# A change to a kernel

A Trainium2 kernel in raw Bass. Each change is traced through the code before it is run; then its result is given, and at the end why.

## The inputs

From the reference program:

~~~python
kernel_name = 'mk_conv_attn_hybrid_d2_conv_nhwc128_r4_824e5c'
~~~

The reference program's inputs, by name, type and shape:

~~~text
x: float32 [16, 16, 16, 32]
L0_conv_w_qkv: float32 [32, 384]
L0_conv_w_out: float32 [128, 32]
L0_conv_b_out: float32 [32]
L0_conv_g_ln: float32 [32]
L0_conv_b_ln: float32 [32]
L1_attn_Wq: float32 [32, 32]
L1_attn_Wk: float32 [32, 32]
L1_attn_Wv: float32 [32, 32]
L1_ffn_W: float32 [32, 32]
L1_ffn_V: float32 [32, 32]
L1_ffn_gamma: float32 [32]
L1_ffn_beta: float32 [32]
~~~

## The kernel

This version passes the check below. Parts that the changes do not touch are left out, as marked.

~~~python
from contextlib import ExitStack
import numpy as np
import concourse.bass as bass
from concourse import mybir
ALU = mybir.AluOpType
ACT = mybir.ActivationFunctionType
F32 = mybir.dt.float32
BF16 = mybir.dt.bfloat16
I32 = mybir.dt.int32
AX_X = mybir.AxisListType.X
P = 128
def conv_attn_rnn(nc, x, w_qkv, w_out, b_out, g_ln, b_ln, w_q, w_k, w_v, w_ffn, v_ffn, gamma, beta, out):
    B, HH, WW, C = x.shape
    T = HH * WW
    G = P // C
    R = B // G
    HALVES = T // P
    HEADS = w_out.shape[0] // C
    TW = HALVES * P
    RC = G * HALVES * C
    ATTN_SCALE = float(C) ** -0.5
    MASKED = -1e30
    EPS = 1e-5
    assert (P, G, R, HALVES, HEADS) == (128, 4, 4, 2, 4)
    STRIDE = 8
    CHUNKS = T // STRIDE
    WARM = 12
    LEAD = -(-WARM // STRIDE)
    STEPS = WARM + STRIDE
    AGREE = 2.0 ** -20
    with ExitStack() as ctx:
        def sb(name, shape, dt=F32):
            return ctx.enter_context(nc.sbuf_tensor(name, shape, dt))
        def sem(name):
            return ctx.enter_context(nc.semaphore(name))
        bank = [ctx.enter_context(nc.psum_tensor(f"bank{i}", [P, 512], F32)) for i in range(8)]
# ... lines 37 to 49 left out
        w_raw = sb("w_raw", [C, 3 * P + 5 * C + 2])
        small4 = sb("small4", [P, 5 * C + 2])
        gam4 = small4[:, 5 * C:5 * C + 1]
        bet4 = small4[:, 5 * C + 1:5 * C + 2]
        small_bd = sb("small_bd", [P, 5, G, C])
        wvT_bd = sb("wvT_bd", [P, P])
# ... lines 56 to 61 left out
        rep_id = sb("rep_id", [C, G, C])
        negid_b = sb("negid_b", [P, P], BF16)
        blockmask = sb("blockmask", [P, HEADS, C])
        groupavg = sb("groupavg", [P, G, C])
# ... lines 66 to 79 left out
        xb = sb("xb", [P, R, G * HALVES, C])
        qmax_b = sb("qmax_b", [P, R, HALVES, G, HEADS], BF16)
        kmax_b = sb("kmax_b", [P, R, G], BF16)
        qshift = sb("qshift", [P, R, P], BF16)
        kshift = sb("kshift", [P, R, P], BF16)
        eqk = sb("eqk", [P, R, G, 512])
        gram = sb("gram", [C + 1, R, G * P])
# ... lines 87 to 129 left out
        s_wsmall = sem("s_wsmall")
        s_rep = sem("s_rep")
        s_wqkv4 = sem("s_wqkv4")
        s_small4 = sem("s_small4")
        s_wout = sem("s_wout")
        s_lnp = sem("s_lnp")
# ... lines 136 to 145 left out
        s_xnk = sem("s_xnk")
        s_xn1 = sem("s_xn1")
        s_xb = sem("s_xb")
        s_wqkb = sem("s_wqkb")
        s_wprep = sem("s_wprep")
        s_wpe = sem("s_wpe")
        s_wev = sem("s_wev")
        s_maxA = sem("s_maxA")
        s_redA = sem("s_redA")
        s_negA = sem("s_negA")
        s_shA = sem("s_shA")
        s_qk = sem("s_qk")
        s_expA = sem("s_expA")
# ... lines 159 to 203 left out
        s_worst = sem("s_worst")
        s_votes = sem("s_votes")
        s_flag = sem("s_flag")
        s_mm = sem("s_mm")
        s_state = sem("s_state")
        s_kept = sem("s_kept")
        def batches(dram, r, h):
            rows = dram.rearrange("(g r) (h q) w c -> r h (q w) g c", g=G, h=HALVES)
            return rows[r, h]
        def place(s):
            at = (s - WARM) // STRIDE
            return (s - WARM) % STRIDE, at, max(0, -at)
        def step_by_step(engine):
            engine.wait_ge(s_flag, 1)
            return engine.If(engine.value_load(again[0:1, 0:1], min_val=0, max_val=P) > 0)
        xbank = [bank[4], bank[5], bank[6], bank[5]]
        assert R == 4
        block = ctx.enter_context(nc.Block())
        @block.sync
        def _(sp):
            def load(r):
                for h in range(HALVES):
                    sp.dma_start(x_tok[:, r, h], batches(x, r, h)).then_inc(s_x[r], 16)
            load(0)
            sp.dma_start(w_raw[:, 0:3 * P], w_qkv).then_inc(s_wraw, 16)
            load(1)
            load(2)
            sp.dma_start(wout_sb[:], w_out).then_inc(s_wout, 16)
            sp.dma_start(brow[C:C + 1, :], b_out.rearrange("(a c) -> a c", a=1)).then_inc(s_wout, 16)
            load(3)
            sp.dma_start(gln_bc[:], g_ln.partition_broadcast(P)).then_inc(s_lnp, 16)
            sp.dma_start(bln_bc[:], b_ln.partition_broadcast(P)).then_inc(s_lnp, 16)
            for n, w in enumerate((w_q, w_k, w_v, w_ffn, v_ffn)):
                sp.dma_start(w_raw[:, 3 * P + n * C:3 * P + (n + 1) * C], w).then_inc(s_wsmall, 16)
            for n, w in enumerate((gamma, beta)):
                at = 3 * P + 5 * C + n
                sp.dma_start(w_raw[:, at:at + 1], w.rearrange("(c a) -> c a", a=1)).then_inc(s_wsmall, 16)
            def store(time):
                for r in range(R):
                    sp.wait_ge(s_fin, time * R + r + 1)
                    for h in range(HALVES):
                        sp.dma_start(batches(out, r, h), out_tok[:, r, h]).then_inc(s_stored, 16)
            store(0)
            with step_by_step(sp):
                store(1)
                sp.wait_ge(s_stored, 2 * 16 * R * HALVES)
            sp.wait_ge(s_stored, 16 * R * HALVES)
        @block.gpsimd
        def _(pool):
            count = [0]
            def link(ins):
                count[0] += 1
                ins.then_inc(s_pool, 1)
                pool.wait_ge(s_pool, count[0])
            def select(t, op, fill, base, pattern, mult=1):
                return pool.affine_select(out=t, in_=t, compare_op=op, fill=fill, base=base,
                                          pattern=pattern, channel_multiplier=mult)
            link(pool.memset(ident[:], 0.0))
            select(ident[:], ALU.not_equal, 1.0, 0, [[-1, P]]).then_inc(s_ident, 1)
            link(pool.memset(rep_id[:], 0.0))
            select(rep_id[:], ALU.not_equal, 1.0, 0, [[0, G], [-1, C]]).then_inc(s_ident, 1)
            link(pool.memset(halfneg[:], -0.5))
            link(pool.memset(sel32[:], 0.0))
            def gn(r):
                pool.wait_ge(s_gnve, r + 1)
                pool.tensor_tensor(gn_rs[:, r:r + 1], gn_ve[:, r:r + 1], halfneg[:, 0:1], ALU.pow).then_inc(s_gnrs, 1)
            def gn_cast(r):
                pool.wait_ge(s_xnT, r + 1)
                pool.tensor_copy(xnT_b[:, r], xnT[:, r]).then_inc(s_xnTb, 1)
            gn(0)
            link(select(sel32[:], ALU.not_equal, 1.0, 0, [[-HEADS, 8], [-1, HEADS], [0, C]]))
            gn(1)
            link(pool.memset(sel4[:], 0.0))
            select(sel4[:], ALU.not_equal, 1.0, 0, [[-1, G], [0, P]]).then_inc(s_const, 1)
            gn(2)
            gn_cast(1)
            link(pool.memset(blockmask[:], 1.0))
            link(select(blockmask[:], ALU.is_ge, 0.0, 0, [[-C, HEADS], [0, C]]))
            select(blockmask[:], ALU.is_ge, 0.0, C - 1, [[C, HEADS], [0, C]], -1).then_inc(s_const, 1)
            gn(3)
            gn_cast(2)
            gn_cast(3)
            pool.wait_ge(s_lnp, 32)
            for r in range(R):
                pool.wait_ge(s_x[r], 16 * HALVES)
                pool.tensor_tensor(xb[:, r], x_tok[:, r].rearrange("p h g c -> p (h g) c"),
                                   bln_bc[:, None, :].broadcast_to([P, 8, C]), ALU.add).then_inc(s_xb, 1)
            link(pool.memset(sel8[:], 0.0))
            link(select(sel8[:], ALU.not_equal, 1.0, 0, [[-1, 8], [0, P]]))
# ... lines 293 to 295 left out
            link(select(mask_st[:], ALU.is_ge, MASKED, 0, [[1, P]], -1))
            link(pool.memset(groupavg[:], 0.0))
            for g in range(G - 1):
                link(select(groupavg[:], ALU.not_equal, 1.0 / G, -C * g, [[0, G], [-1, C]]))
            select(groupavg[:], ALU.not_equal, 1.0 / G, -C * (G - 1), [[0, G], [-1, C]]).then_inc(s_const, 1)
            def heads(r):
                pool.wait_ge(s_z4, G * (r + 1))
                link(pool.tensor_tensor(z4[:, r, :, 0:2 * C], z4[:, r, :, 0:2 * C], z4[:, r, :, 2 * C:4 * C], ALU.add))
                pool.tensor_tensor(z[:, r], z4[:, r, :, 0:C], z4[:, r, :, C:2 * C], ALU.add).then_inc(s_z, 1)
                pool.wait_ge(s_z, r + 1)
                pool.tensor_tensor(zg[:, r], z[:, r], gln_bc[:, None, :].broadcast_to([P, 8, C]),
                                   ALU.mult).then_inc(s_zg, 1)
            def power(n, r):
                pool.wait_ge(s_ve[n], r + 1)
                pool.tensor_tensor(ln_rs[:, n, r], ln_ve[:, n, r], halfneg[:], ALU.pow).then_inc(s_rs[n], 1)
            heads(0)
            power(0, 0)
            heads(1)
            power(1, 0)
            power(0, 1)
            heads(2)
            power(1, 1)
            power(0, 2)
            heads(3)
            power(1, 2)
            power(0, 3)
            power(1, 3)
            for r in range(R):
                power(2, r)
            pool.wait_ge(s_bnve, 1)
            pool.tensor_tensor(bn_sc[:, 1:2], bn_sc[:, 0:1], halfneg[:, 0:1], ALU.pow).then_inc(s_bnrs, 1)
            pool.memset(state[:, :, 0:STRIDE - 1], 0.0).then_inc(s_kept, 1)
            with step_by_step(pool):
                with pool.Fori(0, CHUNKS) as j:
                    pool.wait_ge(s_state, (j + 1) * STRIDE + 1)
                    pool.tensor_copy(ys[:, :, bass.ds(j, 1), :], state[:, :, None, :]).then_inc(s_kept, 1)
        @block.scalar
        def _(act):
            def evac(dst, src, ready, n, done):
                act.wait_ge(ready, n)
                act.copy(dst, src).then_inc(done, 1)
            evac(wqkv4[:], bank[0][:, 0:3 * P], s_rep, 1, s_wqkv4)
            for r in range(R):
                evac(xn1[:, r, :, :, 0:C], xbank[r][:, 0:256].rearrange("p (h g c) -> p h g c", h=2, g=G),
                     s_xnk, r + 1, s_xn1)
            evac(small4[:], bank[7][:, 0:5 * C + 2], s_rep, 2, s_small4)
            def exp_a(r):
                for g in range(G):
                    act.wait_ge(s_qk, r * G + g + 1)
                    act.activation(eqk[:, r, g], bank[g][:], ACT.Exp).then_inc(s_expA, 1)
            def square(n, src, r):
                act.wait_ge(s_sqin[n], r + 1)
                act.activation(sq[:, n, r], src[:, r], ACT.Square).then_inc(s_sq[n], 1)
            def square_z(r):
                act.wait_ge(s_z, r + 1)
                act.activation(sq[:, 0, r], z[:, r], ACT.Square).then_inc(s_sq[0], 1)
            def gram_out(r):
                evac(gram[:, r], bank[4][0:C + 1, :], s_gram, r + 1, s_gramS)
            def project(r):
                evac(tnT[:, r], bank[5][:, 0:TW], s_T, r + 1, s_tnT)
                evac(tnT_b[:, r], bank[5][:, 0:TW], s_T, r + 1, s_tnTb)
                evac(uT[:, r], bank[6][:, 0:TW], s_u, r + 1, s_uT)
                evac(uT_b[:, r], bank[6][:, 0:TW], s_u, r + 1, s_uTb)
                evac(v1[:, r, :, :, 0:C], bank[6][:, 256:512].rearrange("p (h g c) -> p h g c", h=2, g=G),
                     s_u, r + 1, s_v1)
            def values_out(r):
                evac(pvT[:, r], bank[7][:].rearrange("p (b t) -> p b t", b=2), s_pv, 2 * (r + 1), s_pvT)
            def exp_b(r):
                for g in range(G):
                    act.wait_ge(s_st, r * G + g + 1)
                    act.activation(probsT[:, r, g], bank[g][:, 0:3 * P], ACT.Exp).then_inc(s_expB, 1)
            def finish(r):
                evac(tn2T[:, r], bank[4][:, 0:TW], s_T2, r + 1, s_tn2T)
                evac(wxT[:, r], bank[4][:, 0:TW], s_wx, r + 1, s_wxS)
            def square_1(r):
                square(1, tc[:, 0], r)
            def square_2(r):
                square(2, tc[:, 1], r)
            exp_a(0)
            gram_out(0)
            for r in range(1, R):
                if r >= 2:
                    square_z(r - 2)
                exp_a(r)
                if r < R - 1:
                    gram_out(r)
                if r >= 2:
                    square_1(r - 2)
            project(0)
            gram_out(3)
            square_z(2)
            project(1)
            exp_b(0)
            square_z(3)
            square_1(2)
            project(2)
            square_1(3)
            exp_b(1)
            values_out(0)
            project(3)
            square_2(0)
            exp_b(2)
            values_out(1)
            finish(0)
            square_2(1)
            exp_b(3)
            values_out(2)
            finish(1)
            square_2(2)
            values_out(3)
            finish(2)
            square_2(3)
            act.activation(table_in[:], halfneg[:, 0:1], ACT.Sigmoid)
            finish(3)
            for s in range(STEPS):
                m, at, j0 = place(s)
                dst = warm[:, s, :, j0:] if s < WARM else ys[:, :, :, s - WARM]
                if s == 0:
                    act.wait_ge(s_rows, 2)
                    act.wait_ge(s_wxn, 1)
                    src = wxn[:, m, :, 0:CHUNKS - j0]
                else:
                    act.wait_ge(s_pre, s)
                    src = bank[s % 2][:, 0:R * CHUNKS].rearrange("p (r j) -> p r j", r=R)[:, :, j0:]
# ... lines 420 to 427 left out
        def _(dve):
            count = [0]
            def link(ins):
                count[0] += 1
                ins.then_inc(s_dve, 1)
                dve.wait_ge(s_dve, count[0])
            dve.memset(qshift[:], 0.0)
            dve.memset(kshift[:], 0.0)
            dve.memset(sshift[:], 0.0)
            dve.memset(ones_f[:], 1.0)
# ... lines 438 to 441 left out
            dve.tensor_copy(ident_b[:], ident[:])
            link(dve.tensor_scalar(negid_b[:], ident[:], -1.0, None, ALU.mult))
            def gn_stats_of(r):
                dve.wait_ge(s_xT, r + 1)
                link(dve.bn_stats(gn_stats[:, r], xbank[r][:, 0:TW]))
                link(dve.bn_aggr(gn_mv[:, r], gn_stats[:, r]))
                dve.tensor_scalar(gn_ve[:, r:r + 1], gn_mv[:, r, 1:2], EPS, None, ALU.add).then_inc(s_gnve, 1)
            def gn_apply(r):
                dve.wait_ge(s_gnrs, r + 1)
                dve.tensor_scalar(xnT[:, r], xbank[r][:, 0:TW], gn_mv[:, r, 0:1], gn_rs[:, r:r + 1],
                                  ALU.subtract, ALU.mult).then_inc(s_xnT, 1)
            def weights_1():
                dve.wait_ge(s_const, 2)
                dve.wait_ge(s_wout, 32)
                for b in range(G):
                    dve.tensor_copy(ctxo[:, b, :, P:P + HEADS],
                                    blockmask[:, :, 0:1].rearrange("p h o -> p o h").broadcast_to([P, G, HEADS]))
                link(dve.tensor_reduce(wout_sum[:], wout_sb[:], AX_X, ALU.add))
                link(dve.tensor_scalar(wout_sum[:], wout_sum[:], 1.0 / C, None, ALU.mult))
                link(dve.tensor_scalar(wout_c[:], wout_sb[:], wout_sum[:, 0:1], ATTN_SCALE, ALU.subtract, ALU.mult))
                dve.tensor_tensor(wout_bd[:], wout_c[:, None, :].broadcast_to([P, HEADS, C]), blockmask[:],
                                  ALU.mult).then_inc(s_wprep, 1)
                link(dve.tensor_reduce(bsum[C:C + 1, :], brow[C:C + 1, :], AX_X, ALU.add))
                link(dve.tensor_scalar(bsum[C:C + 1, :], bsum[C:C + 1, :], 1.0 / C, None, ALU.mult))
                dve.tensor_scalar(proj[C:C + 1, 0:C], brow[C:C + 1, :], bsum[C:C + 1, 0:1], None, ALU.subtract)
                dve.memset(proj[C:C + 1, P:P + 1], 1.0)
            def weights_2():
                dve.wait_ge(s_wpe, 1)
                dve.tensor_copy(wv_t[:], bank[7][:, 0:C]).then_inc(s_wev, 1)
            def weights_3():
                dve.wait_ge(s_wpe, 2)
                dve.tensor_copy(proj[0:C, 0:P], bank[7][0:C, 0:P]).then_inc(s_wev, 1)
            def weights_4():
                dve.wait_ge(s_small4, 1)
                dve.tensor_tensor(small_bd[:], small4[:, 0:5 * C].rearrange("p (n c) -> p n c", n=5)[:, :, None, :]
                                  .broadcast_to([P, 5, G, C]), blockmask[:, None].broadcast_to([P, 5, G, C]),
                                  ALU.mult).then_inc(s_wprep, 1)
            def weights_5():
                dve.wait_ge(s_wpe, 3)
                dve.tensor_scalar(score_bd[:], bank[7][:, 0:P], ATTN_SCALE, None, ALU.mult)
                dve.tensor_copy(wvT_bd[:], bank[7][:, P:2 * P])
                dve.tensor_copy(wT_bd[:], bank[7][:, 2 * P:3 * P])
                dve.tensor_copy(vT_bd[:], bank[7][:, 3 * P:4 * P]).then_inc(s_wev, 1)
                dve.memset(v1[:, :, :, :, C + 1:], 0.0)
                dve.memset(v1[:, :, :, :, C:C + 1], 1.0)
                dve.memset(warm[:, :, :, 0:LEAD], 0.0).then_inc(s_rows, 1)
            def max_a(r):
                for g in range(G):
                    dve.wait_ge(s_maxA, r * G + g + 1)
                    dve.tensor_reduce(qmax_b[:, r, :, g, :],
                                      bank[g][:, 0:256].rearrange("p (h e d) -> p h e d", h=2, d=C), AX_X, ALU.max)
                    dve.tensor_reduce(kmax_b[:, r, g:g + 1], bank[g][:, 256:512], AX_X, ALU.max).then_inc(s_redA, 1)
            def shift_a(r):
                dve.wait_ge(s_negA, r + 1)
                dve.tensor_copy(qshift[0:32, r], bank[5][0:32, 384:])
                dve.tensor_copy(kshift[0:G, r], bank[6][0:G, 384:]).then_inc(s_shA, 1)
            def contexts(r):
                m = [bank[5 + half][:, 0:272].rearrange("p (g n) -> p g n", g=2) for half in range(2)]
                for half in range(2):
                    dve.wait_ge(s_ctx, 2 * r + half + 1)
                    ins = dve.reciprocal(ksum_r[:, r, 2 * half:2 * half + 2], m[half][:, :, P])
                link(ins)
                for g in range(G):
                    ins = dve.scalar_tensor_tensor(
                        out=ctxo[:, r, g, 0:P], in0=m[g // 2][:, g % 2, 0:P], scalar=ksum_r[:, r, g:g + 1],
                        in1=blockmask[:].rearrange("p h c -> p (h c)"), op0=ALU.mult, op1=ALU.mult)
                    if g % 2:
                        ins.then_inc(s_ctxS, 1)
            def heads(r, gs):
                for g in gs:
                    dve.wait_ge(s_out, r * G + g + 1)
                    o = bank[(7, 4)[g % 2]][:, 0:264].rearrange("p (h n) -> p h n", h=2)
                    rq = qsum_r[:, r, g].rearrange("p (h e) -> p h e", h=2)
                    link(dve.reciprocal(rq, o[:, :, P:P + HEADS]))
                    dve.tensor_tensor(z4[:, r].rearrange("p (h g) (e c) -> p g h e c", h=2, e=HEADS)[:, g],
                                      o[:, :, 0:P].rearrange("p h (e c) -> p h e c", e=HEADS),
                                      rq[:, :, :, None].broadcast_to([P, 2, HEADS, C]), ALU.mult).then_inc(s_z4, 1)
            def bc(t):
                return t[:, :, None].broadcast_to([P, G * HALVES, C])
            def variance(n, r):
                dve.wait_ge(s_sq[n], r + 1)
                link(dve.tensor_reduce(ln_sum[:, n, r], sq[:, n, r], AX_X, ALU.add))
                dve.tensor_scalar(ln_ve[:, n, r], ln_sum[:, n, r], 1.0 / C, EPS, ALU.mult, ALU.add).then_inc(s_ve[n], 1)
            def center(n, src, r):
                link(dve.tensor_reduce(ln_mean[:, n, r], src[:, r], AX_X, ALU.add))
                link(dve.tensor_scalar(ln_mean[:, n, r], ln_mean[:, n, r], 1.0 / C, None, ALU.mult))
                dve.tensor_tensor(tc[:, n - 1, r], src[:, r], bc(ln_mean[:, n, r]), ALU.subtract).then_inc(s_sqin[n], 1)
            def normalize(n, r):
                dve.wait_ge(s_rs[n], r + 1)
                dve.tensor_tensor(tn[:, n - 1, r].rearrange("p h g c -> p (h g) c"), tc[:, n - 1, r],
                                  bc(ln_rs[:, n, r]), ALU.mult).then_inc(s_tn[n - 1], 1)
            def gain(r):
                dve.wait_ge(s_rs[0], r + 1)
                dve.wait_ge(s_zg, r + 1)
                link(dve.tensor_tensor(zg[:, r], zg[:, r], bc(ln_rs[:, 0, r]), ALU.mult))
                dve.wait_ge(s_xb, r + 1)
                link(dve.tensor_tensor(t1[:, r], zg[:, r], xb[:, r], ALU.add))
                center(1, t1, r)
            def max_b(r):
                for g in range(G):
                    dve.wait_ge(s_maxB, r * G + g + 1)
                    dve.tensor_reduce(smax_b[:, r, 0, g:g + 1], bank[g][:, 0:P], AX_X, ALU.max)
                    dve.tensor_reduce(smax_b[:, r, 1, g:g + 1], bank[g][:, P:3 * P], AX_X, ALU.max).then_inc(s_redB, 1)
            def shift_b(r):
                dve.wait_ge(s_negB, r + 1)
                dve.tensor_copy(sshift[0:8, r], bank[5][0:8, 0:P]).then_inc(s_shB, 1)
            def attend(r):
                dve.wait_ge(s_pvk, r + 1)
                pv = bank[7][:].rearrange("p (k n) -> p k n", n=2 * C)
                link(dve.reciprocal(psum_r[:, r], pv[:, :, C]))
                dve.tensor_tensor(attn[:, r], pv[:, :, 0:C], bc(psum_r[:, r]), ALU.mult).then_inc(s_attn, 1)
                dve.wait_ge(s_attn, r + 1)
                link(dve.tensor_tensor(t2[:, r], attn[:, r], t1[:, r], ALU.add))
                center(2, t2, r)
            def wx_stats(r):
                dve.wait_ge(s_wxS, r + 1)
                link(dve.bn_stats(bn_stats[:, r], wxT[:, r]))
            gn_stats_of(0)
            dve.wait_ge(s_wqkv4, 1)
            dve.tensor_copy(wqk4_b[:], wqkv4[:, 0:2 * P]).then_inc(s_wqkb, 1)
            gn_apply(0)
            dve.wait_ge(s_xnT, 1)
            dve.tensor_copy(xnT_b[:, 0], xnT[:, 0]).then_inc(s_xnTb, 1)
            gn_stats_of(1)
            gn_apply(1)
            gn_stats_of(2)
            max_a(0)
            gn_apply(2)
            shift_a(0)
            weights_2()
            gn_stats_of(3)
            weights_1()
            gn_apply(3)
            weights_3()
            weights_4()
            weights_5()
            for r in range(R):
                if r >= 3:
                    normalize(1, r - 3)
                if r >= 2:
                    variance(0, r - 2)
                if r >= 1:
                    heads(r - 1, (0, 1))
                if r + 1 < R:
                    max_a(r + 1)
                    shift_a(r + 1)
                else:
                    gain(r - 2)
                if r >= 1:
                    heads(r - 1, (2, 3))
                if r >= 2 and r + 1 == R:
                    variance(1, r - 2)
                contexts(r)
                if r >= 2 and r + 1 < R:
                    gain(r - 2)
                    variance(1, r - 2)
            normalize(1, 1)
            variance(0, 2)
            max_b(0)
            heads(3, (0, 1))
            shift_b(0)
            heads(3, (2, 3))
            gain(2)
            variance(1, 2)
            normalize(1, 2)
            max_b(1)
            shift_b(1)
            variance(0, 3)
            gain(3)
            variance(1, 3)
            normalize(1, 3)
            for r in range(R):
                if r + 2 < R:
                    max_b(r + 2)
                    shift_b(r + 2)
                attend(r)
                variance(2, r)
                normalize(2, r)
                if r >= 1:
                    wx_stats(r - 1)
            wx_stats(R - 1)
            link(dve.bn_aggr(bn_mv[:], bn_stats[:].rearrange("p r n -> p (r n)")))
            link(dve.tensor_copy(bn_in[:, 0:1], bn_mv[:, 0:1]))
# ... lines 625 to 639 left out
            def residual(time):
                for r in range(R):
                    dve.wait_ge(s_yT, time * R + r + 1)
                    dve.tensor_tensor(
                        out_tok[:, r].rearrange("p h g c -> p (h g c)"), bank[4 + r][:, 0:TW],
                        t2[:, r].rearrange("p k c -> p (k c)"), ALU.add).then_inc(s_fin, 1)
            dve.memset(state[:, :, STRIDE - 1:], 0.0).then_inc(s_state, 1)
            residual(0)
            link(dve.tensor_tensor(diff[:], warm[:, WARM - 1, :, 1:], ys[:, :, 0:CHUNKS - 1, STRIDE - 1], ALU.subtract))
            link(dve.tensor_tensor(diff[:], diff[:], diff[:], ALU.mult))
            link(dve.tensor_reduce(worst[:, 0:1], diff[:].rearrange("p r j -> p (r j)"), AX_X, ALU.max))
            dve.tensor_scalar(worst[:, 1:2], worst[:, 0:1], AGREE ** 2, None, ALU.is_gt).then_inc(s_worst, 1)
            dve.wait_ge(s_votes, 1)
            dve.tensor_copy(again[:], bank[0][0:1, 0:1]).then_inc(s_flag, 1)
            with step_by_step(dve):
                dve.wait_ge(s_stored, 16 * R * HALVES)
                residual(1)
        @block.tensor
        def _(pe):
            def rows(t, g):
                return t[C * g:C * (g + 1)]
            rep = rep_id[:].rearrange("p g c -> p (g c)")
            def x_in(r):
                pe.wait_ge(s_x[r], 16 * HALVES)
                for h in range(HALVES):
                    ins = pe.transpose(xbank[r][:, h * P:(h + 1) * P], x_tok[:, r, h].rearrange("p g c -> p (g c)"),
                                       ident[:])
                ins.then_inc(s_xT, 1)
            def x_back(r):
                pe.wait_ge(s_xnT, r + 1)
                for h in range(HALVES):
                    ins = pe.transpose(xbank[r][:, h * P:(h + 1) * P], xnT[:, r, h * P:(h + 1) * P], ident[:])
                ins.then_inc(s_xnk, 1)
            def value_weights():
                pe.transpose(bank[7][:, 0:C], wqkv4[0:C, 2 * P:3 * P], ident[0:C, 0:C]).then_inc(s_wpe, 1)
            def projection():
                pe.wait_ge(s_wev, 1)
                pe.wait_ge(s_wprep, 1)
                pe.matmul(bank[7][0:C, 0:P], wv_t[:], wout_bd[:].rearrange("p h c -> p (h c)"),
                          start=True, stop=True).then_inc(s_wpe, 1)
            def small_rows():
                pe.wait_ge(s_wsmall, 16 * 7)
                pe.wait_ge(s_wev, 2)
                pe.matmul(bank[7][:, 0:5 * C + 2], rep, w_raw[:, 3 * P:], start=True, stop=True).then_inc(s_rep, 1)
            def small_blocks():
                pe.wait_ge(s_wprep, 2)
                bd = [small_bd[:, n].rearrange("p g c -> p (g c)") for n in range(5)]
                pe.matmul(bank[7][:, 0:P], bd[0], bd[1], start=True, stop=True)
                for n in range(3):
                    ins = pe.transpose(bank[7][:, (n + 1) * P:(n + 2) * P], bd[2 + n], ident[:])
                ins.then_inc(s_wpe, 1)
            def max_a(r):
                if r == 0:
                    pe.wait_ge(s_wqkb, 1)
                pe.wait_ge(s_xnTb, r + 1)
                for h in range(HALVES):
                    for g in range(G):
                        if r and h == 0:
                            pe.wait_ge(s_expA, (r - 1) * G + g + 1)
                        pe.matmul(bank[g][:, h * P:(h + 1) * P], rows(xnT_b, g)[:, r, h * P:(h + 1) * P],
                                  rows(wqk4_b, g)[:, 0:P], start=True, stop=True)
                for g in range(G):
                    pe.matmul(bank[g][:, 256:512], rows(wqk4_b, g)[:, P:2 * P], rows(xnT_b, g)[:, r, :],
                              start=True, stop=True).then_inc(s_maxA, 1)
            def neg_a(r):
                if r == 0:
                    pe.wait_ge(s_xn1, 3)
                pe.wait_ge(s_redA, G * (r + 1))
                pe.matmul(bank[5][0:32, 384:], qmax_b[:, r].rearrange("p h g e -> p (h g e)"), negid_b[:],
                          start=True, stop=True)
                pe.matmul(bank[6][0:G, 384:], kmax_b[:, r], negid_b[:], start=True, stop=True).then_inc(s_negA, 1)
            def queries(r):
                for g in range(G):
                    pe.wait_ge(s_redA, r * G + g + 1)
                    pe.matmul(bank[g][:, 0:256], rows(wqkv4, g)[:, 0:P], rows(xnT, g)[:, r, :],
                              start=True, stop=True)
            def keys(r, h):
                for g in range(G):
                    pe.matmul(bank[g][:, 256 + h * P:256 + (h + 1) * P], rows(xnT, g)[:, r, h * P:(h + 1) * P],
                              rows(wqkv4, g)[:, P:2 * P], start=False, stop=True, skip_group_check=True)
            def shifts_a(r):
                pe.wait_ge(s_shA, r + 1)
                if r == 0:
                    pe.wait_ge(s_const, 1)
                for g in range(G):
                    for h in range(HALVES):
                        pe.matmul(bank[g][:, h * P:(h + 1) * P], sel32[:, h * G + g, :], qshift[:, r],
                                  start=False, stop=True, skip_group_check=True)
                    for h in range(HALVES):
                        ins = pe.matmul(bank[g][:, 256 + h * P:256 + (h + 1) * P], sel4[:, g, :], kshift[:, r],
                                        start=False, stop=True, skip_group_check=True)
                    ins.then_inc(s_qk, 1)
            def grams(r):
                if r:
                    pe.wait_ge(s_z4, G * (r - 1) + 2 if r + 1 < R else G * r)
                for g in range(G):
                    pe.wait_ge(s_expA, r * G + g + 1)
                    for h in range(HALVES):
                        ins = pe.matmul(bank[4][0:C + 1, g * P:(g + 1) * P], xn1[:, r, h, g, :],
                                        eqk[:, r, g, 256 + h * P:256 + (h + 1) * P], start=(h == 0), stop=(h == 1))
                ins.then_inc(s_gram, 1)
            def contexts(r):
                pe.wait_ge(s_gramS, r + 1)
                if r == 0:
                    pe.wait_ge(s_wev, 2)
                    pe.wait_ge(s_xn1, R)
                if r + 1 < R:
                    pe.wait_ge(s_shA, r + 2)
                for g in range(G):
                    ins = pe.matmul(bank[5 + g // 2][:, 136 * (g % 2):136 * (g % 2) + P + 1],
                                    gram[:, r, g * P:(g + 1) * P], proj[:], start=True, stop=True)
                    if g % 2:
                        ins.then_inc(s_ctx, 1)
            def outs(r, gs):
                if r == 0 and gs[0] == 0:
                    pe.wait_ge(s_wev, 3)
                for g in gs:
                    pe.wait_ge(s_ctxS, 2 * r + g // 2 + 1)
                    if r * G + g >= 2:
                        pe.wait_ge(s_z4, r * G + g - 1)
                    if g == 3 and r + 2 < R:
                        pe.wait_ge(s_gramS, r + 2)
                    for h in range(HALVES):
                        ins = pe.matmul(bank[(7, 4)[g % 2]][:, h * 132:(h + 1) * 132], eqk[:, r, g, h * P:(h + 1) * P],
                                        ctxo[:, r, g, :], start=True, stop=True)
                    ins.then_inc(s_out, 1)
            def turn(r):
                if r == 1:
                    pe.wait_ge(s_tnTb, 1)
                if r == 2:
                    pe.wait_ge(s_ctxS, 2 * R)
                if r >= 2:
                    pe.wait_ge(s_shB, r - 1)
                pe.wait_ge(s_tn[0], r + 1)
                for h in range(HALVES):
                    ins = pe.transpose(bank[5][:, h * P:(h + 1) * P], tn[:, 0, r, h].rearrange("p g c -> p (g c)"),
                                       ident[:])
                ins.then_inc(s_T, 1)
            def project(r):
                if r:
                    pe.wait_ge(s_v1, r)
                pe.wait_ge(s_tnT, r + 1)
                pe.matmul(bank[6][:, 0:TW], score_bd[:], tnT[:, r], start=True, stop=True)
                for h in range(HALVES):
                    ins = pe.matmul(bank[6][:, 256 + h * P:256 + (h + 1) * P], tnT[:, r, h * P:(h + 1) * P],
                                    wvT_bd[:], start=True, stop=True)
                ins.then_inc(s_u, 1)
            def max_b(r):
                if r == 0:
                    pe.wait_ge(s_const, 3)
                pe.wait_ge(s_tnTb, r + 1)
                pe.wait_ge(s_uTb, r + 1)
                if r:
                    pe.wait_ge(s_expB, r * G)
                else:
                    pe.wait_ge(s_expA, R * G)
                for h in range(HALVES):
                    for g in range(G):
                        pe.matmul(bank[g][:, h * P:h * P + (h + 1) * P], rows(uT_b, g)[:, r, h * P:(h + 1) * P],
                                  rows(tnT_b, g)[:, r, 0:(h + 1) * P], start=(h == 0), stop=True,
                                  skip_group_check=(h == 1))
                for g in range(G):
                    for h in range(HALVES):
                        ins = pe.matmul(bank[g][:, 2 * h * P:(2 * h + 1) * P], ident_b[:], mask_ts[:],
                                        start=False, stop=True, skip_group_check=True)
                    ins.then_inc(s_maxB, 1)
            def neg_b(r):
                pe.wait_ge(s_redB, G * (r + 1))
                pe.wait_ge(s_tnTb, min(r + 2, R))
                pe.matmul(bank[5][0:8, 0:P], smax_b[:, r].rearrange("p h g -> p (h g)"), negid_b[:],
                          start=True, stop=True).then_inc(s_negB, 1)
            def scores(r, ks):
                for g in range(G):
                    pe.wait_ge(s_redB, r * G + g + 1)
                    pe.matmul(bank[g][:, 256 * ks:256 * ks + TW - ks * P], rows(tnT, g)[:, r, ks * P:(ks + 1) * P],
                              rows(uT, g)[:, r, ks * P:TW], start=(ks == 0), stop=True,
                              skip_group_check=(ks == 1))
            def masks(r):
                for g in range(G):
                    for ks in range(HALVES):
                        pe.matmul(bank[g][:, 256 * ks:256 * ks + P], ident_b[:], mask_st[:],
                                  start=False, stop=True, skip_group_check=True)
            def shifts_b(r):
                pe.wait_ge(s_shB, r + 1)
                for g in range(G):
                    for ks in range(HALVES):
                        for qs in range(ks, HALVES):
                            at = 256 * ks + (qs - ks) * P
                            ins = pe.matmul(bank[g][:, at:at + P], sel8[:, qs * G + g, :], sshift[:, r],
                                            start=False, stop=True, skip_group_check=True)
                    ins.then_inc(s_st, 1)
            def values(r, b):
                if r:
                    pe.wait_ge(s_attn, r)
                else:
                    pe.wait_ge(s_z4, G * R)
                pe.wait_ge(s_v1, r + 1)
                for g in (2 * b, 2 * b + 1):
                    pe.wait_ge(s_expB, r * G + g + 1)
                    for ks in range(HALVES):
                        ins = pe.matmul(bank[7][64 * (g % 2):64 * (g % 2) + 64, b * TW + ks * P:(b + 1) * TW],
                                        v1[:, r, ks, g, :], probsT[:, r, g, 256 * ks:TW + ks * P],
                                        start=(ks == 0), stop=(ks == 1))
                ins.then_inc(s_pv, 1)
            def values_back(r):
                pe.wait_ge(s_pvT, r + 1)
                for h in range(HALVES):
                    for b in range(2):
                        ins = pe.transpose(bank[7][:, (2 * h + b) * P:(2 * h + b + 1) * P],
                                           pvT[:, r, b, h * P:(h + 1) * P], ident[:])
                ins.then_inc(s_pvk, 1)
            def keep_awake(n, columns=512):
                for _ in range(n):
                    pe.matmul(bank[7][:, 0:columns], ident_b[:], sel8[:, 0:columns // P, :], start=True, stop=True)
            def turn_2(r):
                pe.wait_ge(s_tn[1], r + 1)
                if r:
                    pe.wait_ge(s_wxS, r)
                for h in range(HALVES):
                    ins = pe.transpose(bank[4][:, h * P:(h + 1) * P], tn[:, 1, r, h].rearrange("p g c -> p (g c)"),
                                       ident[:])
                ins.then_inc(s_T2, 1)
            def ffn(r):
                pe.wait_ge(s_tn2T, r + 1)
                pe.matmul(bank[4][:, 0:TW], wT_bd[:], tn2T[:, r], start=True, stop=True).then_inc(s_wx, 1)
            pe.wait_ge(s_ident, 2)
            x_in(0)
            pe.wait_ge(s_wraw, 16)
            pe.matmul(bank[0][:, 0:3 * P], rep, w_raw[:, 0:3 * P], start=True, stop=True).then_inc(s_rep, 1)
            x_in(1)
            x_in(2)
            x_back(0)
            pe.wait_ge(s_wqkv4, 1)
            max_a(0)
            value_weights()
            x_back(1)
            queries(0)
            x_back(2)
            neg_a(0)
            keys(0, 0)
            keys(0, 1)
            shifts_a(0)
            x_in(3)
            projection()
            x_back(3)
            small_rows()
            small_blocks()
            for r in range(R):
                if r >= 1:
                    outs(r - 1, (0, 1))
                if r + 1 < R:
                    max_a(r + 1)
                    grams(r)
                    queries(r + 1)
                    neg_a(r + 1)
                    outs(r - 1, (2,) if r else ())
                    keys(r + 1, 0)
                    outs(r - 1, (3,) if r else ())
                    contexts(r)
                    keys(r + 1, 1)
                    shifts_a(r + 1)
                else:
                    turn(0)
                    outs(r - 1, (2, 3))
                    project(0)
                    grams(r)
                    pe.wait_ge(s_tnTb, 1)
                    pe.wait_ge(s_v1, 1)
                    contexts(r)
            max_b(0)
            pe.wait_ge(s_ctxS, 2 * R)
            turn(1)
            outs(3, (0, 1))
            scores(0, 0)
            neg_b(0)
            project(1)
            scores(0, 1)
            outs(3, (2, 3))
            masks(0)
            shifts_b(0)
            for r in range(R):
                if r >= 1:
                    values(r - 1, 0)
                if r + 1 < R:
                    max_b(r + 1)
                if r >= 1:
                    values(r - 1, 1)
                if r + 2 < R:
                    turn(r + 2)
                if r >= 2:
                    turn_2(r - 2)
                if r + 1 < R:
                    scores(r + 1, 0)
                if r + 1 < R:
                    neg_b(r + 1)
                if r >= 1:
                    values_back(r - 1)
                if r + 2 < R:
                    project(r + 2)
                if r >= 2:
                    ffn(r - 2)
                if r + 1 < R:
                    scores(r + 1, 1)
# ... lines 943 to 952 left out
            pe.matmul(bank[6][:, 0:2], groupavg[:].rearrange("p g c -> p (g c)"), bn_in[:],
                      start=True, stop=True).then_inc(s_bnp, 1)
            keep_awake(6)
            def part(s):
                return bank[s % 2][:, 0:R * CHUNKS].rearrange("p (r j) -> p r j", r=R)
            def inputs(s):
                m, at, j0 = place(s)
                if s >= 3:
                    pe.wait_ge(s_y, s - 1)
                if s < STRIDE:
                    pe.wait_ge(s_wxn, s + 1)
                pe.matmul(part(s)[:, :, j0:], ident[:], wxn[:, m, :, j0 + at:CHUNKS + at], start=True, stop=False)
            inputs(1)
            for s in range(1, STEPS):
                j0 = place(s)[2]
                src = warm[:, s - 1, :, j0:] if s <= WARM else ys[:, :, :, s - 1 - WARM]
                pe.wait_ge(s_y, s)
                pe.matmul(part(s)[:, :, j0:], vT_bd[:], src, start=False, stop=True).then_inc(s_pre, 1)
                if s + 1 < STEPS:
                    inputs(s + 1)
                    keep_awake(1, P)
            def back(time):
                for r in range(R):
                    if time:
                        pe.wait_ge(s_fin, R)
                    else:
                        pe.wait_ge(s_y, STEPS)
                    for h in range(HALVES):
                        js = slice(h * CHUNKS // 2, (h + 1) * CHUNKS // 2)
                        ins = pe.transpose(bank[4 + r][:, h * P:(h + 1) * P],
                                           ys[:, r, js].rearrange("p j m -> p (j m)"), ident[:])
                    ins.then_inc(s_yT, 1)
            back(0)
            pe.wait_ge(s_worst, 1)
            pe.matmul(bank[0][0:1, 0:1], worst[:, 1:2], ones_f[:], start=True, stop=True).then_inc(s_votes, 1)
            with step_by_step(pe):
                with pe.Fori(0, CHUNKS) as j:
                    for m in range(STRIDE):
                        pe.matmul(bank[m % 4][:, 0:R], ident[:], wxn[:, m, :, bass.ds(j, 1)], start=True, stop=False)
                        pe.wait_ge(s_state, j * STRIDE + (m + 1))
                        pe.matmul(bank[m % 4][:, 0:R], vT_bd[:], state[:, :, (m + STRIDE - 1) % STRIDE],
                                  start=False, stop=True).then_inc(s_mm, 1)
                pe.wait_ge(s_kept, CHUNKS + 1)
                back(1)
_INS = ["x", "L0_conv_w_qkv", "L0_conv_w_out", "L0_conv_b_out", "L0_conv_g_ln", "L0_conv_b_ln", "L1_attn_Wq",
        "L1_attn_Wk", "L1_attn_Wv", "L1_ffn_W", "L1_ffn_V", "L1_ffn_gamma", "L1_ffn_beta"]
def kernel(**inputs):
# ... lines 1000 to 1003 left out
    for name in _INS:
        a = np.ascontiguousarray(inputs[name])
        arrays[f"in_{name}_dram"] = a
        args.append(nc.dram_tensor(f"in_{name}_dram", a.shape, mybir.dt.from_np(a.dtype), kind="ExternalInput").ap())
    shape = np.asarray(inputs["x"]).shape
    args.append(nc.dram_tensor("out_0_dram", shape, F32, kind="ExternalOutput").ap())
    conv_attn_rnn(nc, *args)
    r = _run(nc, [arrays], core_ids=[0])
    return r.results[0]["out_0_dram"]
~~~

## The check

Each version is built for the chip and then run in the instruction-level simulator with its race detector on. The run must end, and the outputs must be finite and agree with the reference within bounds. A version can fail by a data race, a semaphore race, a deadlock, NaN or inf, wrong values, a read of memory that it has not written, or a refusal by the build. The simulator fills memory that was never written with NaN and refuses most reads of bytes that still belong to an earlier tile. The race detector takes semaphore waits and drains, with what follows from them, as order. Queue order serves between TensorE's matmuls and transposes, except in the row-tile case below; on another engine it does not order a compute instruction's write after an earlier compute instruction's read, whatever the distance. It also counts as data races, when nothing orders them, two engines on one PSUM bank and 32-partition quadrant, reads included; two matmuls from different row tiles of one tiling mode into one bank and quadrant; and two Pool instructions in which different Q7 cores both read or both write the same 16 partitions, the cores being counted from each operand's start partition. A wait on an engine's compute instruction covers its earlier compute instructions. Most reads of SBUF or PSUM bytes last written under another tensor's name are refused, padding included.

## Change 1, to the kernel above

~~~diff
--- before.py
+++ after.py
@@ -218,6 +218,8 @@
             return engine.If(engine.value_load(again[0:1, 0:1], min_val=0, max_val=P) > 0)
         xbank = [bank[4], bank[5], bank[6], bank[5]]
         assert R == 4
+        def neg_banks(r):
+            return (bank[7], bank[7]) if r == 0 else (bank[5], bank[5])
         block = ctx.enter_context(nc.Block())
         @block.sync
         def _(sp):
@@ -271,8 +273,8 @@
                 pool.wait_ge(s_xnT, r + 1)
                 pool.tensor_copy(xnT_b[:, r], xnT[:, r]).then_inc(s_xnTb, 1)
             gn(0)
+            gn(1)
             link(select(sel32[:], ALU.not_equal, 1.0, 0, [[-HEADS, 8], [-1, HEADS], [0, C]]))
-            gn(1)
             link(pool.memset(sel4[:], 0.0))
             select(sel4[:], ALU.not_equal, 1.0, 0, [[-1, G], [0, P]]).then_inc(s_const, 1)
             gn(2)
@@ -310,14 +312,14 @@
                 pool.tensor_tensor(ln_rs[:, n, r], ln_ve[:, n, r], halfneg[:], ALU.pow).then_inc(s_rs[n], 1)
             heads(0)
             power(0, 0)
+            power(1, 0)
             heads(1)
-            power(1, 0)
             power(0, 1)
             heads(2)
             power(1, 1)
             power(0, 2)
+            power(1, 2)
             heads(3)
-            power(1, 2)
             power(0, 3)
             power(1, 3)
             for r in range(R):
@@ -335,10 +337,9 @@
                 act.wait_ge(ready, n)
                 act.copy(dst, src).then_inc(done, 1)
             evac(wqkv4[:], bank[0][:, 0:3 * P], s_rep, 1, s_wqkv4)
-            for r in range(R):
+            def xn1_out(r):
                 evac(xn1[:, r, :, :, 0:C], xbank[r][:, 0:256].rearrange("p (h g c) -> p h g c", h=2, g=G),
                      s_xnk, r + 1, s_xn1)
-            evac(small4[:], bank[7][:, 0:5 * C + 2], s_rep, 2, s_small4)
             def exp_a(r):
                 for g in range(G):
                     act.wait_ge(s_qk, r * G + g + 1)
@@ -371,8 +372,12 @@
                 square(1, tc[:, 0], r)
             def square_2(r):
                 square(2, tc[:, 1], r)
+            for r in range(3):
+                xn1_out(r)
             exp_a(0)
+            xn1_out(3)
             gram_out(0)
+            evac(small4[:], bank[7][:, 0:5 * C + 2], s_rep, 2, s_small4)
             for r in range(1, R):
                 if r >= 2:
                     square_z(r - 2)
@@ -386,9 +391,9 @@
             square_z(2)
             project(1)
             exp_b(0)
-            square_z(3)
             square_1(2)
             project(2)
+            square_z(3)
             square_1(3)
             exp_b(1)
             values_out(0)
@@ -493,8 +498,8 @@
                     dve.tensor_reduce(kmax_b[:, r, g:g + 1], bank[g][:, 256:512], AX_X, ALU.max).then_inc(s_redA, 1)
             def shift_a(r):
                 dve.wait_ge(s_negA, r + 1)
-                dve.tensor_copy(qshift[0:32, r], bank[5][0:32, 384:])
-                dve.tensor_copy(kshift[0:G, r], bank[6][0:G, 384:]).then_inc(s_shA, 1)
+                dve.tensor_copy(qshift[0:32, r], neg_banks(r)[0][0:32, 384:])
+                dve.tensor_copy(kshift[0:G, r], neg_banks(r)[1][0:G, 256:384]).then_inc(s_shA, 1)
             def contexts(r):
                 m = [bank[5 + half][:, 0:272].rearrange("p (g n) -> p g n", g=2) for half in range(2)]
                 for half in range(2):
@@ -566,15 +571,13 @@
             gn_apply(1)
             gn_stats_of(2)
             max_a(0)
+            weights_2()
             gn_apply(2)
             shift_a(0)
-            weights_2()
             gn_stats_of(3)
             weights_1()
             gn_apply(3)
             weights_3()
-            weights_4()
-            weights_5()
             for r in range(R):
                 if r >= 3:
                     normalize(1, r - 3)
@@ -585,26 +588,25 @@
                 if r + 1 < R:
                     max_a(r + 1)
                     shift_a(r + 1)
-                else:
+                if r == 0:
+                    weights_4()
+                    weights_5()
+                if r >= 2:
                     gain(r - 2)
+                    variance(1, r - 2)
                 if r >= 1:
                     heads(r - 1, (2, 3))
-                if r >= 2 and r + 1 == R:
-                    variance(1, r - 2)
                 contexts(r)
-                if r >= 2 and r + 1 < R:
-                    gain(r - 2)
-                    variance(1, r - 2)
             normalize(1, 1)
             variance(0, 2)
             max_b(0)
             heads(3, (0, 1))
             shift_b(0)
-            heads(3, (2, 3))
             gain(2)
             variance(1, 2)
+            max_b(1)
             normalize(1, 2)
-            max_b(1)
+            heads(3, (2, 3))
             shift_b(1)
             variance(0, 3)
             gain(3)
@@ -661,6 +663,8 @@
             rep = rep_id[:].rearrange("p g c -> p (g c)")
             def x_in(r):
                 pe.wait_ge(s_x[r], 16 * HALVES)
+                if r == 3:
+                    pe.wait_ge(s_xn1, 2)
                 for h in range(HALVES):
                     ins = pe.transpose(xbank[r][:, h * P:(h + 1) * P], x_tok[:, r, h].rearrange("p g c -> p (g c)"),
                                        ident[:])
@@ -703,11 +707,13 @@
                               start=True, stop=True).then_inc(s_maxA, 1)
             def neg_a(r):
                 if r == 0:
-                    pe.wait_ge(s_xn1, 3)
+                    pe.wait_ge(s_wev, 1)
+                if r == 1:
+                    pe.wait_ge(s_xn1, R)
                 pe.wait_ge(s_redA, G * (r + 1))
-                pe.matmul(bank[5][0:32, 384:], qmax_b[:, r].rearrange("p h g e -> p (h g e)"), negid_b[:],
+                pe.matmul(neg_banks(r)[0][0:32, 384:], qmax_b[:, r].rearrange("p h g e -> p (h g e)"), negid_b[:],
                           start=True, stop=True)
-                pe.matmul(bank[6][0:G, 384:], kmax_b[:, r], negid_b[:], start=True, stop=True).then_inc(s_negA, 1)
+                pe.matmul(neg_banks(r)[1][0:G, 256:384], kmax_b[:, r], negid_b[:], start=True, stop=True).then_inc(s_negA, 1)
             def queries(r):
                 for g in range(G):
                     pe.wait_ge(s_redA, r * G + g + 1)
@@ -730,6 +736,8 @@
                                         start=False, stop=True, skip_group_check=True)
                     ins.then_inc(s_qk, 1)
             def grams(r):
+                if r == 0:
+                    pe.wait_ge(s_xn1, 1)
                 if r:
                     pe.wait_ge(s_z4, G * (r - 1) + 2 if r + 1 < R else G * r)
                 for g in range(G):
@@ -742,7 +750,6 @@
                 pe.wait_ge(s_gramS, r + 1)
                 if r == 0:
                     pe.wait_ge(s_wev, 2)
-                    pe.wait_ge(s_xn1, R)
                 if r + 1 < R:
                     pe.wait_ge(s_shA, r + 2)
                 for g in range(G):
@@ -874,24 +881,27 @@
             value_weights()
             x_back(1)
             queries(0)
+            neg_a(0)
             x_back(2)
-            neg_a(0)
             keys(0, 0)
+            x_in(3)
             keys(0, 1)
             shifts_a(0)
-            x_in(3)
             projection()
-            x_back(3)
-            small_rows()
-            small_blocks()
             for r in range(R):
                 if r >= 1:
                     outs(r - 1, (0, 1))
                 if r + 1 < R:
                     max_a(r + 1)
+                    if r == 0:
+                        x_back(3)
                     grams(r)
+                    if r == 0:
+                        small_rows()
                     queries(r + 1)
                     neg_a(r + 1)
+                    if r == 0:
+                        small_blocks()
                     outs(r - 1, (2,) if r else ())
                     keys(r + 1, 0)
                     outs(r - 1, (3,) if r else ())
@@ -914,7 +924,6 @@
             neg_b(0)
             project(1)
             scores(0, 1)
-            outs(3, (2, 3))
             masks(0)
             shifts_b(0)
             for r in range(R):
@@ -922,6 +931,8 @@
                     values(r - 1, 0)
                 if r + 1 < R:
                     max_b(r + 1)
+                if r == 0:
+                    outs(3, (2, 3))
                 if r >= 1:
                     values(r - 1, 1)
                 if r + 2 < R:
~~~

### Trace

1. The hunks, in order.
- `neg_banks(r)`: bank 7 twice for r=0, bank 5 twice otherwise.
- Pool: `gn(1)` moves ahead of the sel32 select; `power(1,0)` ahead of `heads(1)`; `power(1,2)` ahead of `heads(3)`.
- ScalarE: the fourth xn1 evacuation moves behind `exp_a(0)`, small4's behind `gram_out(0)`, and `square_z(3)` behind `project(2)`.
- VectorE `shift_a`: reads neg_banks, keys now from columns 256:384.
- VectorE order: `weights_2` earlier; `weights_4/5` inside r=0; `gain`/`variance(1)` ahead of `heads(r-1,(2,3))`; `max_b(1)` earlier; `heads(3,(2,3))` later.
- TensorE waits: `x_in(3)` gains s_xn1≥2; `neg_a(0)` swaps s_xn1≥3 for s_wev≥1; `neg_a(1)` gains s_xn1≥4; `grams(0)` gains s_xn1≥1; `contexts(0)` loses s_xn1≥R.
- TensorE order: `neg_a(0)`, `x_in(3)`, `x_back(3)`, `small_rows`, `small_blocks` and `outs(3,(2,3))` move.

2. Operands of the new neg writes. `neg_banks(r)[1][0:G, 256:384]` is 4 partitions by 128 fp32 columns; the query half is 32 by 128 at 384:512. Together they end at column 512, the bank's edge. Both contract 128 partitions, so no second row tile appears. The second start=True clears bits in quadrant 0 but, as the Trainium skill's PSUM page says, not data, and neither group accumulates, so the query values survive until VectorE copies them.

3. Bank 7 at r=0. Could `neg_a(0)` meet `weights_2`'s read of `bank[7][:, 0:C]`? `pe.wait_ge(s_wev, 1)` closes it; VectorE runs `max_a(0), weights_2, gn_apply(2), shift_a(0)`, and `value_weights` is queued before. Next writer: `projection` follows `shifts_a(0)`, whose `pe.wait_ge(s_shA, 1)` is met by the second copy of `shift_a(0)` and covers the first. Then `weights_3` reads, s_wev=2, `small_rows` writes, ScalarE copies small4, `weights_4` raises s_wprep to 2, and only then does `small_blocks` write. `outs(0)` waits for s_wev≥3. Every handover on bank 7 has a wait.

4. Bank 5 before the loop. `x_in(3)` overwrites what `xn1_out(1)` reads; s_xn1≥2 orders it, and `x_back(1)` already waited s_xnT≥2, ending VectorE's reads. `x_back(3)` waits s_xnT≥4, past `gn_apply(3)`. `neg_a(1)` waits s_xn1≥4, past ScalarE's last read. Neither engine reads bank 5 beside the other.

5. Bank 5 inside the loop. Does `contexts(r)`, writing columns 136:265, hit the key shift at 256:384? The overlap is real: columns 256 to 264. `if r + 1 < R: pe.wait_ge(s_shA, r + 2)` comes first, so `shift_a(r+1)` has read them. In the other direction, `neg_a(2)` at r=1 writes over columns 256:265 of `contexts(0)`'s output. Its wait s_redA≥12 is met by VectorE `max_a(2)`, queued after `contexts(0)`, and a wait covers earlier instructions; `outs(0,(0,1))` also waited s_ctxS≥1, raised after g=1. At r=2, `neg_a(3)` likewise follows `contexts(1)`. At r=3 there is no neg_a, and `turn(0)` follows s_ctxS≥5.

6. Bank 6 and the dropped waits. `contexts(0)` lost s_xn1≥R, yet `neg_a(1)` precedes it on TensorE with that same value, so bank 6's ScalarE read has ended. `grams(0)` reads xn1[0] after its own s_xn1≥1, which also frees bank 4; `grams(1)` follows `neg_a(1)`. The initialisation of the extra xn1 column is left out and not altered.

7. Start-up as a possible deadlock. TensorE: `queries(0)`, `neg_a(0)`, `x_back(2)`, `keys(0,0)`, `x_in(3)`, `keys(0,1)`, `shifts_a(0)`, `projection`. `neg_a(0)` needs `max_a(0)` and `weights_2`, neither depending on later TensorE work. `x_back(2)` needs `gn_apply(2)`, which needs Pool `gn(2)` after s_gnve=3, already produced. `gn(1)` ahead of the select waits only for `gn_stats_of(1)`, so s_const=1 still arrives before `shifts_a(0)` can need it. `x_in(3)` needs the first two xn1 copies, ahead of `exp_a(0)`. VectorE `gn_stats_of(3)` comes after `shift_a(0)`, whose neg is queued. No cycle.

8. r=0 likewise. TensorE: `max_a(1)`, `x_back(3)`, `grams(0)`, `small_rows`, `queries(1)`, `neg_a(1)`, `small_blocks`. ScalarE: `exp_a(0)`, `xn1_out(3)`, `gram_out(0)`, small4. VectorE: `weights_3`, `max_a(1)`, `shift_a(1)`, `weights_4`, `weights_5`, `contexts(0)`. `small_rows` needs `weights_3`, which is ahead of `max_a(1)`; `weights_4` needs small4, after `grams(0)` and `small_rows`. Each need points backwards.

9. Moved `variance(1, r-2)`. At r=2 it precedes `heads(1,(2,3))` and needs `square_1(0)`, behind `exp_a(2)` and `gram_out(2)`. `grams(2)` needs s_z4≥6, given by `heads(1,(0,1))`, already run. Pool `power(1,0)` ahead of `heads(1)` needs s_ve[1]=1 from this variance, and `heads(1)` needs s_z4=8 afterwards: the orders agree. At r=3, `variance(1,1)` needs `square_1(1)` behind `square_z(1)` and `exp_a(3)`; `heads(1)` on Pool has s_z4=8 and qk for r=3 was issued at r=2. It resolves.

10. The tail. Does `variance(1,2)` before `heads(3,(2,3))` stall? It needs `square_1(2)` behind `exp_b(0)`, hence `shifts_b(0)`, now not behind `outs(3,(2,3))`; s_shB=1 is already posted. TensorE `max_b(1)` needs s_expB≥4 and tnTb, uTb of 2, all ahead. `normalize(1,2)` needs `power(1,2)`, now before `heads(3)`. `outs(3,(2,3))` waits s_z4 13 and 14, from `heads(3,(0,1))`. Then `turn(2)`, `project(2)`, and s_z4=16 lets Pool `heads(3)` feed `square_z(3)`, placed after `project(2)` on ScalarE. `variance(0,3)`, `power(0,3)`, `gain(3)`, `square_1(3)` follow in that order. `shift_b(1)` precedes `variance(0,3)`, so `exp_b(1)` is reachable.

11. Do the late `outs(3,(2,3))` collide in bank 7 or 4? `values(0,0)` waits s_z4≥16 and `turn_2(0)` comes still later. `contexts(3)` needed s_gramS≥4, so bank 4 held no gram. Lines 943 to 952, partly the loop's end, are left out; the change leaves them alone.

12. Forecast: no race, stale read or wait cycle was found. The riskiest access is the key shift at bank 5 columns 256:384, overlapping the context columns 256 to 264; `pe.wait_ge(s_shA, r + 2)` one way and `pe.wait_ge(s_redA, G * (r + 1))` the other close it. The version is expected to pass.

Verdict before the run: it passes the check (chance of passing: 90 in 100).

### Result

The version passed the check.

## Why change 1 passed

A near version failed with a data race:

~~~text
PsumBankConflict: PSUM bank conflict (core 0): PE WRITE(bank5) and the earlier Activation READ(bank5) both use PSUM bank 5, partitions 0-31, and nothing orders them: the earlier instruction is Activation instruction #9 and engine PE is only synchronized with Activation instructions through #8.
Prior Instruction I-304 : ACT TensorCopy wait:S[s_xnk]>=4 out=[dt.float32@xn1_set+792:[[1056, 128], [33, 8], [1, 32]]] in=[dt.float32@bank5_set:[[512, 128], [1, 256]]]  update:S[s_xn1]++1
[cut]
~~~

From that version to this one:

~~~diff
--- before.py
+++ after.py
@@ -319,6 +319,6 @@
             power(1, 1)
             power(0, 2)
+            power(1, 2)
             heads(3)
-            power(1, 2)
             power(0, 3)
             power(1, 3)
@@ -392,7 +392,7 @@
             project(1)
             exp_b(0)
-            square_z(3)
             square_1(2)
             project(2)
+            square_z(3)
             square_1(3)
             exp_b(1)
@@ -709,4 +709,6 @@
                 if r == 0:
                     pe.wait_ge(s_wev, 1)
+                if r == 1:
+                    pe.wait_ge(s_xn1, R)
                 pe.wait_ge(s_redA, G * (r + 1))
                 pe.matmul(neg_banks(r)[0][0:32, 384:], qmax_b[:, r].rearrange("p h g e -> p (h g e)"), negid_b[:],
@@ -749,5 +751,4 @@
                 if r == 0:
                     pe.wait_ge(s_wev, 2)
-                    pe.wait_ge(s_xn1, R)
                 if r + 1 < R:
                     pe.wait_ge(s_shA, r + 2)
~~~

The tightest place is bank 5 at `neg_a(1)`. ScalarE now runs `xn1_out(3)` after `exp_a(0)`, and `neg_a(1)` writes `neg_banks(1)[0][0:32, 384:]`, which is bank 5, quadrant 0.

The ScalarE count is one wqkv4 copy (#1), three xn1 copies (#2 to #4), four exponentials (#5 to #8), then `xn1_out(3)` as #9. TensorE waits for s_expA up to 4 in `max_a(1)` and `grams(0)`, which orders it only through #8. The near version's message says exactly this: #9, `wait:S[s_xnk]>=4`, reads bank 5, and PE is "only synchronized with Activation instructions through #8". The PE write is very likely `neg_a(1)`'s query matmul; the message prints only "PE WRITE(bank5)", partitions 0-31.

The near version kept `pe.wait_ge(s_xn1, R)` in `contexts(0)`, which TensorE reaches after `neg_a(1)`. This version puts it in `neg_a(1)`, before both matmuls, and the later `contexts(0)` inherits it.

In the kernel before change 1 all four xn1 copies preceded `exp_a(0)`, so s_expA covered them.

The deciding rule, stated by the check and the Trainium skill's PSUM page, is that two engines on one bank and quadrant must be ordered, whatever the columns. No chip run is shown.

The trace in hindsight. The forecast was right. Step 4 decided it: "`neg_a(1)` waits s_xn1≥4, past ScalarE's last read", which is the line the near version lacked at that point. Step 6 also holds: `contexts(0)` can drop its wait because `neg_a(1)` precedes it on TensorE. Step 12 gave first place to the overlap of columns 256 to 264 rather than to this handover, which step 4 had already closed. The pass settles, for the simulator, the absence of a wait cycle argued in steps 7 to 10. Steps 6 and 11 leaned in part on left-out lines: the extra xn1 column's initialisation and the lines at the loop's end.

To carry over. When a PSUM read is moved later on its engine, recount which waits of the next writer of that bank and quadrant still cover it, and check that the wait stands before that writer rather than before a later user of the bank.
